# A change to a kernel

A Trainium2 kernel in raw Bass. Each change is traced through the code before it is run; then its result is given, and at the end why.

## The inputs

The reference program's inputs, by name, type and shape:

~~~text
x: float32 [16, 128, 256]
cond_2048: float32 [16, 256]
L0_cond_coupling: float32 [256, 256]
L0_cond_bias: float32 [256]
L0_ffn_W_router: float32 [8, 256]
L0_ffn_W_sgate: float32 [1, 256]
L0_ffn_Ws_gate_up: float32 [256, 1408]
L0_ffn_Ws_down: float32 [704, 256]
L0_ffn_We_gate_up: float32 [8, 256, 352]
L0_ffn_We_down: float32 [8, 176, 256]
~~~

## The kernel

This version passes the check below. Parts that the changes do not touch are left out, as marked.

~~~python
import math
import numpy as np
from contextlib import ExitStack
import concourse.bass as bass
from concourse import mybir
F32 = mybir.dt.float32
F16 = mybir.dt.float16
BF16 = mybir.dt.bfloat16
U32 = mybir.dt.uint32
ALU = mybir.AluOpType
ACT = mybir.ActivationFunctionType
AX = mybir.AxisListType
P = 128
B, T, N = 16, 128, 256
KC = N // P
CB = KC * B
STEPS = 8
BLOCKS = T // STEPS
TOK = STEPS * B
STAGES = 4 * STEPS
E, I_MOE, I_SH = 8, 176, 704
F = E * I_MOE + I_SH
TILES = -(-F // P)
FP = TILES * P
GROUP = 4
UPS = 3
GROUPS = -(-TILES // GROUP)
DT, EPSILON, ALPHA, BETA, CLAMP = 0.01, 0.08, 0.7, 0.8, 20.0
C = [0.5 * DT, 0.5 * DT, DT, DT / 6.0]
SHIFT = ALPHA / BETA
A1 = C[0] * EPSILON
PB = A1 * BETA
PG = A1 * C[0]
W3 = 11184811 / 2.0 ** 25
W1 = 1.0 - 2.0 * W3
P_IN_Q = [1.0 - PB, 2.0 * (1.0 - PB + PB ** 2), (1.0 - 2.0 * PB + 2.0 * PB ** 2 - 2.0 * PB ** 3) / 3.0]
P_NEXT = 1.0 - PB / 3.0 * (6.0 - 6.0 * PB + 4.0 * PB ** 2 - 2.0 * PB ** 3)
Q_NEXT = [PG / 3.0 * x for x in (1.0 - 2.0 * PB + 2.0 * PB ** 2 - 2.0 * PB ** 3, 2.0 - 2.0 * PB + 2.0 * PB ** 2,
# ... lines 39 to 44 left out
R4_Q3 = 2.0 * W3 - 2.0 * PG / 3.0
assert np.float32(R3_Q1) == 1.0
SQUARE = math.sqrt(C[0] / 3.0)
THIRD = [c / 3.0 for c in C]
LINEAR = [C[0] + 1.0, C[1], C[2], C[3] + W1]
def err(z):
    return float(np.float32(z)) - z
R4_SUM = float(np.float32(R4_Q1)) * (1.0 + float(np.float32(R4_Q2 / R4_Q1)) + float(np.float32(R4_Q3 / R4_Q1)))
LINEAR[3] -= (R4_SUM - (R4_Q1 + R4_Q2 + R4_Q3) + R4_Q2 * err(LINEAR[0]) + R4_Q3 * (err(R2_Q1) + err(LINEAR[1]))
              + LINEAR[3] * (err(LINEAR[2]) + err(R3_Q2)))
P_LOW, P_HIGH = [C[0] * (c - SHIFT) / Q_NEXT[0] for c in (-CLAMP, CLAMP)]
P_IN_V1 = -P_IN_Q[0] * Q_NEXT[0] / R2_Q1
P_IN_Y3 = -P_IN_Q[1] * Q_NEXT[0]
P_IN_Y4 = -P_IN_Q[2] * Q_NEXT[0] / R4_Q1
UP_AT = [(3, 3), (4, 4), (6, 6), (7, 7), (9, 10), (11, 11), (12, 12), (13, 13), (15, 15), (16, 16), (18, 19),
         (20, 20), (22, 22), (23, 24), (26, 26), (27, 28), (29, 29)]
SILU_AT = [u[1] + 1 for u in UP_AT]
HIDE_AT = [5, 8, 11, 12, 13, 14, 15, 18, 19, 20, 21, 22, 25, 26, 29, 30, 31]
TURN_AT = 13
SPREAD_AT = [14, 17, 21, 25, 30]
COPY_AT = [SPREAD_AT[j // GROUP] + 1 + (j % GROUP) // 2 for j in range(TILES)]
WEIGH_AT = [16, 17, 18, 20, 21, 22, 24, 25, 26, 28, 29, 30, 34, 37, 38, 40, 41]
POOL_AT = {0, 1, 3, 10, 11, 12, *WEIGH_AT}
DOWN_AT = [17, 18, 19, 21, 23, 24, 25, 27, 28, 30, 31, 33, 37, 40, 41, 42, 46]
FINISH_AT = [STAGES + 16, STAGES + 17]
assert len(UP_AT) == len(HIDE_AT) == len(DOWN_AT) == len(WEIGH_AT) == TILES and len(SPREAD_AT) == GROUPS
assert all(h > s for h, s in zip(HIDE_AT, SILU_AT))
assert all(w >= max(s, c) and d > w for w, s, c, d in zip(WEIGH_AT, HIDE_AT, COPY_AT, DOWN_AT))
assert DOWN_AT[-1] < FINISH_AT[0] and FINISH_AT[-1] <= STAGES + DOWN_AT[0]
def units(st):
    halves = sum(u.count(st) for u in UP_AT)
    downs = DOWN_AT.count(st) + DOWN_AT.count(st + STAGES) + (st == 0)
    return 6 * halves + 8 * downs + 4 * SPREAD_AT.count(st)
WARM = [min(6, max(0, 11 - units(st))) for st in range(STAGES)]
W_PARTS = 8
W_COLS = KC * 2 * F // W_PARTS
SUM_AT = 7
MOST_AT = SUM_AT + W_PARTS
HI_AT = MOST_AT + 5
LO_AT = ([HI_AT + 1] + [s for s in range(HI_AT + 2, STAGES) for _ in range(2)]
         + [STAGES + s for s in (0, 1, 2, 3, 4, 6, 7, 9, 10, 16, 17, 23, 24)])
assert len(LO_AT) == 2 * TILES and all(s > HI_AT + i // 2 for i, s in enumerate(LO_AT))
W_STEPS = 7
HALF = STEPS // 2
X_FIRST = [15, 16]
X_AT = [1, 3]
SPLIT_FIRST = [2, 5]
SPLIT_NEXT = [17, 18, 19, 20]
SPLIT_AT = [23, 24, 27, 28]
ROUTE_OPS = 8
ROUTE_AT = {2: (1,), 3: (2,), 6: (3,), 7: (4,), 9: (6,), 10: (7,)}
ROUTE_MID = {1: (0,)}
ROUTE_LATE = {7: (5,)}
def program(nc, x, cond, coupling, bias, w_up, w_down, w_route, identity, spread, iota, e_base, out):
    ctx = ExitStack()
    with ctx:
        def sb(name, shape, dt=F32):
            return ctx.enter_context(nc.sbuf_tensor(name, shape, dt))
        def pb(name):
            return ctx.enter_context(nc.psum_tensor(name, [P, 512], F32))
        def sem(name):
            return ctx.enter_context(nc.semaphore(name))
# ... lines 107 to 114 left out
        sel = sb("sel", [96, FP], BF16)
        iota_s = sb("iota_s", [P, E])
        e_s = sb("e_s", [P, E])
        ones = sb("ones", [P, P])
# ... lines 119 to 131 left out
        c_un = sb("c_un", [P, 4])
        q_trace = sb("q_trace", [P, KC, STEPS, B])
        q_raw = sb("q_raw", [P, KC, B])
        q_in = [None] + [sb(f"q{k}", [P, KC, B]) for k in (2, 3, 4)]
        p_first = sb("p_first", [P, KC, B])
        p_now = sb("p_now", [P, KC, B])
        p_sum = sb("p_sum", [P, KC, B])
        th_hi = sb("th_hi", [P, KC, B], F16)
        th_lo = sb("th_lo", [P, KC, B], F16)
        square = sb("square", [P, KC, B])
        cubic = sb("cubic", [P, KC, B])
        force = sb("force", [P, KC, B])
        v1 = sb("v1", [P, KC, B])
        y3 = sb("y3", [P, KC, B])
        y4 = sb("y4", [P, KC, B])
        y42 = sb("y42", [P, KC, B])
        rest3 = sb("rest3", [P, KC, B])
        rest4 = sb("rest4", [P, KC, B])
        q_hi = sb("q_hi", [P, KC, TOK], F16)
        q_lo = sb("q_lo", [P, KC, TOK], F16)
        logit = sb("logit", [P, E + 1])
        top = sb("top", [P, 1])
# ... lines 154 to 156 left out
        which = sb("which", [P, 8], U32)
        which_f = sb("which_f", [P, 2])
        total = sb("total", [P, 1])
        share = sb("share", [P, 1])
        prob = sb("prob", [P, 2])
        first = sb("first", [P, E])
        second = sb("second", [P, E])
        gate_t = sb("gate_t", [P, 1])
        comb = sb("comb", [P, E + 1])
# ... lines 166 to 172 left out
        coup_ps = pb("coup_ps")
        route_ps = pb("route_ps")
        up_ps = [pb(f"up_ps{i}") for i in range(UPS)]
        down_ps = pb("down_ps")
        th_ps = pb("th_ps")
        square_ps = pb("square_ps")
        th, square_first = [ps[:, 0:CB].rearrange("p (m b) -> p m b", m=KC) for ps in (th_ps, square_ps)]
        comb_tp = route_ps[0:96, 64:128].bitcast(BF16)
        in_cf = sem("in_cf")
        in_core = sem("in_core")
        in_const = sem("in_const")
        in_x = sem("in_x")
        in_w = sem("in_w")
# ... lines 186 to 198 left out
        q_ready = sem("q_ready")
        q_clipped = sem("q_clipped")
        hi_ready = sem("hi_ready")
        tanh_ready = sem("tanh_ready")
        squared = sem("squared")
        lo_ready = sem("lo_ready")
        summands = sem("summands")
        cubed = sem("cubed")
        p_summed = sem("p_summed")
        y4_ready = sem("y4_ready")
        parted = sem("parted")
        q_split = sem("q_split")
        logits_ready = sem("logits_ready")
        routed = sem("routed")
        exp_ready = sem("exp_ready")
        gate_ready = sem("gate_ready")
        prob_ready = sem("prob_ready")
        turned = sem("turned")
        turned_copied = sem("turned_copied")
# ... lines 218 to 221 left out
        hidden_ready = sem("hidden_ready")
        weighed = sem("weighed")
        down_ready = sem("down_ready")
        out_ready = sem("out_ready")
        stored = sem("stored")
        SETUP_V = 12
        PARTS = 7
        block = ctx.enter_context(nc.Block())
        def q0_of(i):
            return q_trace[:, :, (i - 1) % STEPS, :]
        def blocks(block_of):
            for b in range(BLOCKS):
                block_of(b)
        def ffn_stages(b, st):
            return [(f, at) for f, at in ((b - 2, st + STAGES), (b - 1, st)) if 0 <= f < BLOCKS]
        def tail_stages():
            return [x for st in range(FINISH_AT[-1] + 1) for x in ffn_stages(BLOCKS, st)]
        @block.sync
        def _(sync):
            sync.dma_start(cf[:], coupling).then_inc(in_cf, 16)
            sync.dma_start(ident[:], identity).then_inc(in_cf, 16)
            sync.dma_start(bias_s[:], bias).then_inc(in_core, 16)
            sync.dma_start(xs[:, 0:STEPS], x[:, 0:STEPS]).then_inc(in_x, 16)
            sync.dma_start(q_raw[:], cond).then_inc(in_core, 16)
            sync.dma_start(q_trace[:, :, STEPS - 1, :], cond).then_inc(in_core, 16)
            sync.dma_start(p_first[:], cond).then_inc(in_core, 16)
            sync.dma_start(wf[:], w_up).then_inc(in_w, 16)
            sync.dma_start(xs[:, STEPS:T], x[:, STEPS:T]).then_inc(in_x, 16)
            sync.dma_start(wr[:], w_route).then_inc(in_const, 16)
            sync.dma_start(iota_s[:], iota).then_inc(in_const, 16)
            sync.dma_start(e_s[:], e_base).then_inc(in_const, 16)
            sync.dma_start(sel[:], spread).then_inc(in_const, 16)
            sync.dma_start(wd[:, 0:TILES - 1, :], w_down[0:(TILES - 1) * P, :].rearrange(
                "(j p) n -> p j n", p=P)).then_inc(in_wd, 16)
            sync.dma_start(wd[0:F % P, TILES - 1, :], w_down[(TILES - 1) * P:F, :]).then_inc(in_wd, 16)
            def store(f):
                sync.wait_ge(out_ready, KC * (f + 1))
                sync.dma_start(out[:, :, bass.ts(f, TOK)], out_s[:]).then_inc(stored, 16)
            for f in range(BLOCKS):
                store(f)
            sync.wait_ge(stored, 16 * BLOCKS)
        w_flat = wf[:].rearrange("p k h f -> p (k h f)")
        hidden_flat = hidden[:].rearrange("p j t -> p (j t)")
        def upper(x, steps):
            return x[:, steps].rearrange("p t m b -> p (t m b)").bitcast(BF16)[:, 1::2]
        def flat(x, steps):
            return x[:, steps].rearrange("p t m b -> p (t m b)")
        def w_tile(j):
            cols = slice(j * P, min(F, (j + 1) * P))
            return (wf[:].rearrange("p k h f -> p (k h) f")[:, :, cols],
                    w16[:, 0].rearrange("p k h f -> p (k h) f")[:, :, cols],
                    w16[:, 1].rearrange("p k h f -> p (k h) f")[:, :, cols])
        @block.scalar
        def _(act):
            act.wait_ge(zeroed, 2)
            nc.scalar.activation(gate_t[:], gate_t[:], ACT.Silu)
            act.wait_ge(in_core, 4 * 16)
            nc.scalar.activation(bias_c[:], bias_s[:], ACT.Copy, bias=-SHIFT, scale=1.0).then_inc(setup_a, 1)
            act.wait_ge(setup_a, 1)
            def bias_x(b, m):
                act.wait_ge(in_x, 32 if b else 16)
                nc.scalar.activation(xb[:, bass.ts(b, STEPS), m, :], xs[:, bass.ts(b, STEPS), m, :],
                                     ACT.Identity, bias=bias_c[:, m:m + 1], scale=1.0).then_inc(x_biased, 1)
            for m in range(KC):
                bias_x(0, m)
            def prepare(n):
                if SUM_AT <= n < SUM_AT + W_PARTS:
                    act.wait_ge(in_w, 16)
                    part = n - SUM_AT
                    if part:
                        act.wait_ge(w_summed, part)
                    nc.scalar.activation(hidden_flat[:, 0:W_COLS], w_flat[:, bass.ts(part, W_COLS)], ACT.Abs,
                                         accum_out=w_sum[:, part:part + 1]).then_inc(w_summed, 1)
                if HI_AT <= n < HI_AT + TILES:
                    act.wait_ge(w_scaled, W_STEPS)
                    w, w_hi, _ = w_tile(n - HI_AT)
                    nc.scalar.mul(w_hi, w, scale[:, 1:2]).then_inc(w_hi_ready, 1)
                b, st = n // STAGES, n % STAGES
                for m, at in enumerate(X_AT if b else X_FIRST):
                    if st == at and b + 1 < BLOCKS:
                        bias_x(b + 1, m)
            def tanh(b, st):
                if st % 4:
                    q = q_in[st % 4]
                else:
                    q = q_raw
                if isinstance(b, int) and b == 0 and st == 0:
                    act.wait_ge(in_core, 4 * 16)
                else:
                    act.wait_ge(q_ready, b * STAGES + st)
                nc.scalar.activation(th_hi[:], q[:], ACT.Tanh).then_inc(hi_ready, 1)
                nc.scalar.activation(th, q[:], ACT.Tanh).then_inc(tanh_ready, 1)
                if st % 4 == 0:
                    t = (b * STAGES + st) // 4
                    if t:
                        act.wait_ge(q_clipped, t)
                    nc.scalar.activation(square_first, q0_of(st // 4), ACT.Square, scale=SQUARE).then_inc(squared, 1)
            def ffn(f, st):
                if st == 0:
                    act.wait_ge(q_clipped, (f + 1) * STEPS)
                    if not (isinstance(f, int) and f == 0):
                        act.wait_ge(up_ready, f * TILES)
                    nc.scalar.copy(q_hi[:], q_trace[:].rearrange("p m t b -> p m (t b)")).then_inc(q_split, 1)
                if st == 2:
                    act.wait_ge(routed, f * ROUTE_OPS + 1)
                    nc.scalar.activation(gate_t[:], logit[:, E:E + 1], ACT.Tanh, scale=0.5).then_inc(gate_ready, 1)
                if st == 7:
                    act.wait_ge(routed, f * ROUTE_OPS + 5)
                    nc.scalar.mul(prob[:], best[:, 0:2], share[:, 0:1]).then_inc(prob_ready, 1)
                if st in (11, 12):
                    act.wait_ge(parted, f * PARTS + (3, 5)[st - 11])
                    if st == 11:
                        nc.scalar.copy(comb3[:, 0, 0:E + 1], comb[:]).then_inc(parted, 1)
                    else:
                        nc.scalar.copy(comb3[:, 1, 0:E + 1], comb_r[:]).then_inc(parted, 1)
                if st == TURN_AT + 1:
                    act.wait_ge(turned, f + 1)
                    nc.scalar.copy(comb_t[:], comb_tp).then_inc(turned_copied, 1)
                for j in range(TILES):
                    if SILU_AT[j] == st:
                        act.wait_ge(up_ready, f * TILES + j + 1)
                        if not (isinstance(f, int) and f * TILES + j < 4):
                            act.wait_ge(hidden_ready, f * TILES + j - 3)
                        nc.scalar.activation(act_s[:, j % 4, :], up_ps[(f * TILES + j) % UPS][:, 0:TOK], ACT.Silu,
                                             scale=unscale[:, 1:2]).then_inc(silu_ready, 1)
                    if COPY_AT[j] == st:
                        act.wait_ge(spread_ready, f * GROUPS + j // GROUP + 1)
                        if not (isinstance(f, int) and f == 0):
                            act.wait_ge(weighed, f * TILES + j - TILES + 1)
                        nc.scalar.copy(comb_s[:, j, :], route_ps[:, (j % GROUP) * TOK:(j % GROUP + 1) * TOK]
                                       ).then_inc(comb_copied, 1)
            def one_block(b):
                for st in range(STAGES):
                    tanh(b, st)
                    prepare(b * STAGES + st)
                    for f, at in ffn_stages(b, st):
                        ffn(f, at)
            blocks(one_block)
# ... lines 360 to 362 left out
        def _(pe):
            def turn(col):
                return nc.tensor.matmul(route_ps[0:1, 0:P], most[:, col:col + 1], ident[:], start=True, stop=True)
            def widen(col):
                return nc.tensor.matmul(route_ps[:, 0:1], ones[0:1, :], most1[0:1, col:col + 1], start=True,
                                        stop=True)
# ... lines 369 to 372 left out
            widen(0).then_inc(setup_t, 1)
            def prepare(n):
                if n == MOST_AT:
                    pe.wait_ge(w_scaled, 1)
                    turn(1).then_inc(w_turned, 1)
                if n == MOST_AT + 1:
                    pe.wait_ge(w_scaled, 2)
                    widen(1).then_inc(w_turned, 1)
            def couple(b, st):
                n = b * STAGES + st
                if n == 0:
                    pe.wait_ge(setup_v, 10)
# ... lines 385 to 393 left out
                if n > STAGES:
                    for _ in range(WARM[st - 1]):
                        nc.tensor.matmul(coup_ps[:, 2 * P:3 * P], c16[:, 0, 0, 0:P], c16[:, 0, 0, 0:P],
                                         start=False, stop=True, skip_group_check=True)
                pe.wait_ge(hi_ready, n + 1)
                for part in range(2):
                    for m in range(KC):
                        for k in range(KC):
                            nc.tensor.matmul(coup_ps[:, m * B:(m + 1) * B], c16[:, part, k, m * P:(m + 1) * P],
                                             th_hi[:, k, :], start=False, stop=False, skip_group_check=True)
                pe.wait_ge(lo_ready, b * STAGES + st + 1)
                for m in range(KC):
                    for k in range(KC):
                        last = nc.tensor.matmul(coup_ps[:, m * B:(m + 1) * B], c16[:, 0, k, m * P:(m + 1) * P],
                                                th_lo[:, k, :], start=False, stop=True, skip_group_check=True)
                last.then_inc(summands, 1)
            def ffn(f, st):
                first_block = isinstance(f, int) and f == 0
                if st == 0:
                    pe.wait_ge(q_clipped, (f + 1) * STEPS)
                    if not first_block:
                        pe.wait_ge(comb_copied, f * TILES)
                    for k in range(KC):
                        last = nc.tensor.matmul(route_ps[:, 0:E + 1], q_trace[:, k, :, :], wr[:, k, :],
                                                start=k == 0, stop=k == KC - 1)
                    last.then_inc(logits_ready, 1)
                if st == TURN_AT:
                    pe.wait_ge(parted, (f + 1) * PARTS)
                    if first_block:
                        pe.wait_ge(ident_cast, 1)
                    nc.tensor.transpose(comb_tp, comb3[:].rearrange("p a b -> p (a b)"), ident_b[:]
                                        ).then_inc(turned, 1)
                for g in range(GROUPS):
                    if SPREAD_AT[g] == st:
                        if g == 0:
                            pe.wait_ge(turned_copied, f + 1)
                        else:
                            pe.wait_ge(comb_copied, f * TILES + g * GROUP)
                        tiles = range(g * GROUP, min(TILES, (g + 1) * GROUP))
                        for j in tiles:
                            last = nc.tensor.matmul(route_ps[:, (j % GROUP) * TOK:(j % GROUP + 1) * TOK],
                                                    sel[:, j * P:(j + 1) * P], comb_t[:], start=True, stop=True)
                        last.then_inc(spread_ready, 1)
                for j in range(TILES):
                    for h in range(2):
                        if UP_AT[j][h] == st:
                            if j == h == 0:
                                pe.wait_ge(q_split, (KC + 1) * (f + 1))
                            if h == 0:
                                if first_block:
                                    pe.wait_ge(w_hi_ready, j + 1)
                                    pe.wait_ge(w_lo_ready, 2 * (j + 1))
                                if not (first_block and j < UPS):
                                    pe.wait_ge(hidden_ready, f * TILES + j - UPS + 1)
                            n = 0
                            for k in range(KC):
                                for part, q in ((0, q_hi), (0, q_lo), (1, q_hi)):
                                    last = nc.tensor.matmul(
                                        up_ps[(f * TILES + j) % UPS][:, h * TOK:(h + 1) * TOK],
                                        w16[:, part, k, h, j * P:(j + 1) * P], q[:, k, :],
                                        start=n == 0, stop=n == 3 * KC - 1)
                                    n += 1
                            if h:
                                last.then_inc(up_ready, 1)
                for j in range(TILES):
                    if DOWN_AT[j] == st:
                        pe.wait_ge(weighed, f * TILES + j + 1)
                        if j == 0 and not first_block:
                            pe.wait_ge(out_ready, KC * f)
                        for m in range(KC):
                            last = nc.tensor.matmul(down_ps[:, m * TOK:(m + 1) * TOK],
                                                    wd[:, j, m * P:(m + 1) * P], hidden[:, j, :],
                                                    start=j == m == 0, stop=j == TILES - 1,
                                                    skip_group_check=True)
                        last.then_inc(down_ready, 1)
            def one_block(b):
                for st in range(STAGES):
                    couple(b, st)
                    prepare(b * STAGES + st)
                    if b == 1 and st == 0:
                        pe.wait_ge(in_wd, 2 * 16)
                        pe.wait_ge(in_const, 4 * 16)
                    for f, at in ffn_stages(b, st)[::-1]:
                        ffn(f, at)
                    if b == 0 and st >= STAGES // 2:
                        for _ in range(8):
                            nc.tensor.matmul(up_ps[0][:, 0:P], c16[:, 0, 0, 0:P], c16[:, 0, 0, 0:P], start=True,
                                             stop=True)
# ... lines 482 to 485 left out
        def _(dve):
            done = [0]
            def step(ins):
                done[0] += 1
                ins.then_inc(setup_v, 1)
                dve.wait_ge(setup_v, done[0])
# ... lines 492 to 516 left out
            for x in range(5):
                step(power(x, 0))
            step(nc.vector.tensor_scalar(c16[:, 0], cf[:], scale[:, 0:1], None, ALU.mult))
            step(nc.vector.scalar_tensor_tensor(c16[:, 1], cf[:], scale[:, 0:1], c16[:, 0], ALU.mult,
                                                ALU.subtract))
            step(nc.vector.tensor_scalar(ident_u[:], ident[:], scale[:, 0:1], None, ALU.mult))
            for k in (0, 2, 3):
                last = nc.vector.tensor_scalar(c_un[:, k:k + 1], unscale[:, 0:1], C[k], None, ALU.mult)
            step(last)
            dve.wait_ge(in_core, 4 * 16)
            step(nc.vector.tensor_scalar(p_now[:], p_first[:], SHIFT, C[0] / Q_NEXT[0], ALU.subtract, ALU.mult))
            assert done[0] == SETUP_V
            def split_x(b, part):
                first = b * STEPS + part // 2 * HALF
                steps = slice(first, first + HALF)
                if part % 2 == 0:
                    dve.wait_ge(x_biased, KC * (b + 1))
                    op = nc.vector.scalar_tensor_tensor(flat(x_rest, steps), flat(xb, steps), 1.0,
                                                        upper(xb, steps), ALU.mult, ALU.subtract)
                else:
                    dve.wait_ge(x_split, 4 * b + part)
                    op = nc.vector.scalar_tensor_tensor(flat(x_low, steps), flat(x_rest, steps), 1.0,
                                                        upper(x_rest, steps), ALU.mult, ALU.subtract)
                op.then_inc(x_split, 1)
            split_x(0, 0)
            split_x(0, 1)
            def prepare(n):
                if n == 2:
                    nc.vector.tensor_copy(ident_b[:], ident[:]).then_inc(ident_cast, 1)
                if n == MOST_AT:
                    dve.wait_ge(w_summed, W_PARTS)
                    nc.vector.reduce_sum(most[:, 1:2], w_sum[:], AX.X).then_inc(w_scaled, 1)
                if n == MOST_AT + 1:
                    dve.wait_ge(w_turned, 1)
                    nc.vector.reduce_max(most1[0:1, 1:2], route_ps[0:1, 0:P], AX.X).then_inc(w_scaled, 1)
                if n == MOST_AT + 2:
                    dve.wait_ge(w_turned, 2)
                if MOST_AT + 2 <= n < MOST_AT + 5:
                    for x in ((0, 1), (2, 3), (4,))[n - MOST_AT - 2]:
                        if x:
                            dve.wait_ge(w_scaled, x + 2)
                        power(x, 1).then_inc(w_scaled, 1)
                b, st = n // STAGES, n % STAGES
                if b == 0 and st in SPLIT_FIRST:
                    split_x(0, 2 + SPLIT_FIRST.index(st))
                at = SPLIT_AT if b else SPLIT_NEXT
                if b + 1 < BLOCKS and st in at:
                    split_x(b + 1, at.index(st))
                for i, at in enumerate(LO_AT):
                    if at == n:
                        w, w_hi, w_lo = [x[:, KC * (i % 2):KC * (i % 2 + 1)] for x in w_tile(i // 2)]
                        if i % 2 == 0:
                            dve.wait_ge(w_hi_ready, i // 2 + 1)
                        nc.vector.scalar_tensor_tensor(w_lo, w, scale[:, 1:2], w_hi, ALU.mult, ALU.subtract
                                                       ).then_inc(w_lo_ready, 1)
            def scan_stage(b, st, slot, mid, late):
                i, k = st // 4, st % 4
                n = b * STAGES + st
                t = b * STEPS + i
                q = q_in[k][:] if k else q0_of(i)
                def add(out, q, factor, to):
                    return nc.vector.scalar_tensor_tensor(out, q, factor, to, ALU.mult, ALU.add)
                def add_to_p():
                    add(p_sum[:], q, Q_NEXT[k] / Q_NEXT[0], p_sum[:]).then_inc(p_summed, 1)
                if k == 0 and t:
                    dve.wait_ge(q_ready, n)
                    if i == 1 and b:
                        dve.wait_ge(q_split, (KC + 1) * b)
                    nc.vector.tensor_scalar(q, q_raw[:], CLAMP, -CLAMP, ALU.min, ALU.max).then_inc(q_clipped, 1)
                if k == 0:
                    prepare(n)
                    slot()
                elif k == 1:
                    add(y3[:], p_now[:], P_IN_Y3, q0_of(i))
                elif k == 2:
                    add(rest3[:], q_in[1][:], R3_Q2, y3[:])
                else:
                    dve.wait_ge(y4_ready, t + 1)
                    add(rest4[:], q_in[2][:], R4_Q3 / R4_Q1, y42[:])
                if k:
                    dve.wait_ge(q_ready, n)
                    nc.vector.scalar_tensor_tensor(square[:], q, THIRD[k], q, ALU.mult, ALU.mult).then_inc(squared, 1)
                    add_to_p()
                    dve.wait_ge(squared, n + 1)
                    nc.vector.scalar_tensor_tensor(cubic[:], square[:], LINEAR[k], q, ALU.subtract, ALU.mult
                                                   ).then_inc(cubed, 1)
                mid()
                dve.wait_ge(tanh_ready, n + 1)
                nc.vector.tensor_tensor(th_lo[:], th, th_hi[:], ALU.subtract).then_inc(lo_ready, 1)
                if k == 0:
                    dve.wait_ge(squared, n + 1)
                    nc.vector.scalar_tensor_tensor(cubic[:], square_first, LINEAR[k], q, ALU.subtract, ALU.mult
                                                   ).then_inc(cubed, 1)
                    add(p_sum[:], p_now[:], P_NEXT, q)
                dve.wait_ge(cubed, n + 1)
                rest, factor = ((p_now, -Q_NEXT[0]), (v1, R2_Q1), (rest3, 1.0), (rest4, R4_Q1))[k]
                nc.vector.scalar_tensor_tensor(force[:], rest[:], factor, cubic[:], ALU.mult, ALU.subtract
                                               ).then_inc(summands, 1)
                if k == 0:
                    add(v1[:], p_now[:], P_IN_V1, q)
                elif k == 1:
                    add(y4[:], p_now[:], P_IN_Y4, q0_of(i))
                elif k == 2:
                    add(y42[:], q_in[1][:], R4_Q2 / R4_Q1, y4[:]).then_inc(y4_ready, 1)
                else:
                    dve.wait_ge(p_summed, t * 3 + 3)
                    nc.vector.tensor_scalar(p_now[:], p_sum[:], P_HIGH, P_LOW, ALU.min, ALU.max)
                if k:
                    prepare(n)
                    slot()
                late()
                dve.wait_ge(summands, 2 * (n + 1))
                nc.vector.scalar_tensor_tensor(
                    q_raw[:] if k == 3 else q_in[k + 1][:], coup_ps[:, 0:CB].rearrange("p (m b) -> p m b", m=KC),
                    c_un[:, (0, 0, 2, 3)[k]:(0, 0, 2, 3)[k] + 1], force[:], ALU.mult, ALU.add
                ).then_inc(q_ready, 1)
            def route(f, r):
                if r:
                    dve.wait_ge(routed, f * ROUTE_OPS + r)
                if r == 0:
                    dve.wait_ge(logits_ready, f + 1)
                    op = nc.vector.tensor_copy(logit[:], route_ps[:, 0:E + 1])
                elif r == 1:
                    op = nc.vector.reduce_max(top[:], logit[:, 0:E], AX.X)
                elif r == 2:
                    op = nc.vector.tensor_scalar(shifted[:], logit[:, 0:E], top[:, 0:1], None, ALU.subtract)
                elif r == 3:
                    dve.wait_ge(exp_ready, f + 1)
                    nc.vector.reduce_sum(total[:], expo[:], AX.X)
                    op = nc.vector.max(best[:], expo[:])
                elif r == 4:
                    nc.vector.reciprocal(share[:], total[:])
                    op = nc.vector.max_index(which[:], best[:], expo[:])
                elif r == 5:
                    op = nc.vector.tensor_copy(which_f[:], which[:, 0:2])
                else:
                    rank, one_hot = r - 6, (first, second)[r - 6]
                    if rank == 0:
                        dve.wait_ge(prob_ready, f + 1)
                        if f == 0:
                            dve.wait_ge(in_const, 4 * 16)
                    op = nc.vector.tensor_scalar(one_hot[:], iota_s[:], which_f[:, rank:rank + 1],
                                                 prob[:, rank:rank + 1], ALU.is_equal, ALU.mult)
                op.then_inc(routed, 1)
            def finish_chunk(f, m):
                dve.wait_ge(down_ready, TILES * (f + 1))
                if f:
                    dve.wait_ge(stored, 16 * f)
                nc.vector.tensor_tensor(
                    out_s[:, m, :].rearrange("p (t b) -> p t b", t=STEPS),
                    down_ps[:, m * TOK:(m + 1) * TOK].rearrange("p (t b) -> p t b", t=STEPS),
                    xs[:, bass.ts(f, STEPS), m, :], ALU.add).then_inc(out_ready, 1)
            def ffn(f, st):
                for r in ROUTE_AT.get(st, ()):
                    route(f, r)
                for j in range(TILES):
                    if HIDE_AT[j] == st:
                        dve.wait_ge(silu_ready, f * TILES + j + 1)
                        if f:
                            dve.wait_ge(down_ready, f * TILES + j - TILES + 1)
                        nc.vector.tensor_tensor(hidden[:, j, :], act_s[:, j % 4, :],
                                                up_ps[(f * TILES + j) % UPS][:, TOK:2 * TOK], ALU.mult
                                                ).then_inc(hidden_ready, 1)
                if st in FINISH_AT:
                    finish_chunk(f, FINISH_AT.index(st))
            def ffn_mid(f, st):
                for r in ROUTE_MID.get(st, ()):
                    route(f, r)
            def ffn_late(f, st):
                for r in ROUTE_LATE.get(st, ()):
                    route(f, r)
            def one_block(b):
                for st in range(STAGES):
                    def slot(st=st):
                        for f, at in ffn_stages(b, st):
                            ffn(f, at)
                    def mid(st=st):
                        for f, at in ffn_stages(b, st):
                            ffn_mid(f, at)
                    def late(st=st):
                        for f, at in ffn_stages(b, st):
                            ffn_late(f, at)
                    scan_stage(b, st, slot, mid, late)
            blocks(one_block)
            dve.wait_ge(q_ready, BLOCKS * STAGES)
            nc.vector.tensor_scalar(q_trace[:, :, STEPS - 1, :], q_raw[:], CLAMP, -CLAMP, ALU.min, ALU.max
                                    ).then_inc(q_clipped, 1)
            for f, at in tail_stages():
                ffn(f, at)
                ffn_mid(f, at)
                ffn_late(f, at)
        @block.gpsimd
        def _(pool):
            pool.wait_ge(setup_v, SETUP_V)
            def ffn(f, st):
                if st < KC:
                    pool.wait_ge(q_split, (KC + 1) * f + 1)
                    nc.gpsimd.tensor_tensor(q_lo[:, st], q_trace[:, st].rearrange("p t b -> p (t b)"), q_hi[:, st],
                                            ALU.subtract).then_inc(q_split, 1)
                if st == 3:
                    pool.wait_ge(routed, f * ROUTE_OPS + 3)
                    if f == 0:
                        pool.wait_ge(in_const, 4 * 16)
                    nc.gpsimd.tensor_tensor(expo[:], e_s[:], shifted[:], ALU.pow).then_inc(exp_ready, 1)
                if st == 10:
                    pool.wait_ge(routed, (f + 1) * ROUTE_OPS)
                    pool.wait_ge(gate_ready, f + 1)
                    nc.gpsimd.tensor_tensor(comb[:, 0:E], first[:], second[:], ALU.add).then_inc(parted, 1)
                    nc.gpsimd.tensor_scalar(comb[:, E:E + 1], gate_t[:], 0.5, 0.5, ALU.mult, ALU.add
                                            ).then_inc(parted, 1)
                    pool.wait_ge(parted, f * PARTS + 2)
                    nc.gpsimd.tensor_scalar(comb[:], comb[:], unscale[:, 1:2], None, ALU.mult).then_inc(parted, 1)
                if st == 11:
                    pool.wait_ge(parted, f * PARTS + 4)
                    nc.gpsimd.tensor_tensor(comb_r[:], comb[:], comb3[:, 0, 0:E + 1], ALU.subtract
                                            ).then_inc(parted, 1)
                if st == 12:
                    pool.wait_ge(parted, f * PARTS + 6)
                    nc.gpsimd.tensor_tensor(comb3[:, 2, 0:E + 1], comb_r[:], comb3[:, 1, 0:E + 1],
                                            ALU.subtract).then_inc(parted, 1)
                for j in range(TILES):
                    if WEIGH_AT[j] == st:
                        pool.wait_ge(hidden_ready, f * TILES + j + 1)
                        pool.wait_ge(comb_copied, f * TILES + j + 1)
                        nc.gpsimd.tensor_tensor(hidden[:, j, :], hidden[:, j, :], comb_s[:, j, :], ALU.mult
                                                ).then_inc(weighed, 1)
            def one_block(b):
                for st in range(STAGES):
                    for f, at in ffn_stages(b, st):
                        if at in POOL_AT:
                            pool.wait_ge(summands, 2 * (b * STAGES + st + 1))
                            ffn(f, at)
            blocks(one_block)
            for f, at in tail_stages():
                ffn(f, at)
def kernel(x, cond_2048, L0_cond_coupling, L0_cond_bias, L0_ffn_W_router, L0_ffn_W_sgate,
           L0_ffn_Ws_gate_up, L0_ffn_Ws_down, L0_ffn_We_gate_up, L0_ffn_We_down):
# ... lines 754 to 757 left out
    def features_first(w):
        w = np.asarray(w)
        return np.ascontiguousarray(w.reshape(KC, P, *w.shape[1:]).swapaxes(0, 1))
# ... lines 761 to 770 left out
    arrays = {
# ... lines 772 to 780 left out
        "iota": np.tile(np.arange(E, dtype=np.float32), (P, 1)),
# ... lines 782 to 784 left out
    args = {n: nc.dram_tensor(f"in_{n}", a.shape, mybir.dt.from_np(a.dtype), kind="ExternalInput").ap()
            for n, a in arrays.items()}
    out = nc.dram_tensor("out_0", (P, KC, T * B), F32, kind="ExternalOutput").ap()
# ... lines 788 to 792 left out
~~~

## The check

Each version is built for the chip and then run in the instruction-level simulator with its race detector on. The run must end, and the outputs must be finite and agree with the reference within bounds. A version can fail by a data race, a semaphore race, a deadlock, NaN or inf, wrong values, a read of memory that it has not written, or a refusal by the build. The simulator fills memory that was never written with NaN and refuses most reads of bytes that still belong to an earlier tile. The race detector takes semaphore waits and drains, with what follows from them, as order. Queue order serves between TensorE's matmuls and transposes, except in the row-tile case below; on another engine it does not order a compute instruction's write after an earlier compute instruction's read, whatever the distance. It also counts as data races, when nothing orders them, two engines on one PSUM bank and 32-partition quadrant, reads included; two matmuls from different row tiles of one tiling mode into one bank and quadrant; and two Pool instructions in which different Q7 cores both read or both write the same 16 partitions, the cores being counted from each operand's start partition. A wait on an engine's compute instruction covers its earlier compute instructions. Most reads of SBUF or PSUM bytes last written under another tensor's name are refused, padding included.

## Change 1, to the kernel above

~~~diff
--- before.py
+++ after.py
@@ -56,20 +56,20 @@
 P_IN_V1 = -P_IN_Q[0] * Q_NEXT[0] / R2_Q1
 P_IN_Y3 = -P_IN_Q[1] * Q_NEXT[0]
 P_IN_Y4 = -P_IN_Q[2] * Q_NEXT[0] / R4_Q1
-UP_AT = [(3, 3), (4, 4), (6, 6), (7, 7), (9, 10), (11, 11), (12, 12), (13, 13), (15, 15), (16, 16), (18, 19),
-         (20, 20), (22, 22), (23, 24), (26, 26), (27, 28), (29, 29)]
+UP_AT = [(2, 2), (3, 3), (4, 4), (6, 6), (8, 8), (9, 10), (11, 11), (12, 12), (13, 13), (15, 15), (16, 16), (17, 18),
+         (20, 20), (22, 22), (23, 24), (26, 26), (27, 28)]
 SILU_AT = [u[1] + 1 for u in UP_AT]
-HIDE_AT = [5, 8, 11, 12, 13, 14, 15, 18, 19, 20, 21, 22, 25, 26, 29, 30, 31]
+HIDE_AT = [4, 7, 8, 10, 11, 12, 13, 14, 15, 18, 19, 21, 22, 25, 26, 29, 30]
 TURN_AT = 13
 SPREAD_AT = [14, 17, 21, 25, 30]
 COPY_AT = [SPREAD_AT[j // GROUP] + 1 + (j % GROUP) // 2 for j in range(TILES)]
-WEIGH_AT = [16, 17, 18, 20, 21, 22, 24, 25, 26, 28, 29, 30, 34, 37, 38, 40, 41]
-POOL_AT = {0, 1, 3, 10, 11, 12, *WEIGH_AT}
-DOWN_AT = [17, 18, 19, 21, 23, 24, 25, 27, 28, 30, 31, 33, 37, 40, 41, 42, 46]
+WEIGH_AT = [17, 18, 19, 21, 22, 23, 25, 26, 27, 29, 30, 31, 32, 37, 38, 39, 42]
+POOL_AT = {1, 2, 3, 9, 11, 12, *WEIGH_AT}
+DOWN_AT = [18, 19, 21, 23, 24, 25, 27, 28, 29, 30, 31, 33, 37, 39, 41, 42, 46]
 FINISH_AT = [STAGES + 16, STAGES + 17]
 assert len(UP_AT) == len(HIDE_AT) == len(DOWN_AT) == len(WEIGH_AT) == TILES and len(SPREAD_AT) == GROUPS
 assert all(h > s for h, s in zip(HIDE_AT, SILU_AT))
-assert all(w >= max(s, c) and d > w for w, s, c, d in zip(WEIGH_AT, HIDE_AT, COPY_AT, DOWN_AT))
+assert all(w > max(s, c) and d > w for w, s, c, d in zip(WEIGH_AT, HIDE_AT, COPY_AT, DOWN_AT))
 assert DOWN_AT[-1] < FINISH_AT[0] and FINISH_AT[-1] <= STAGES + DOWN_AT[0]
 def units(st):
     halves = sum(u.count(st) for u in UP_AT)
@@ -89,12 +89,11 @@
 X_FIRST = [15, 16]
 X_AT = [1, 3]
 SPLIT_FIRST = [2, 5]
-SPLIT_NEXT = [17, 18, 19, 20]
-SPLIT_AT = [23, 24, 27, 28]
-ROUTE_OPS = 8
-ROUTE_AT = {2: (1,), 3: (2,), 6: (3,), 7: (4,), 9: (6,), 10: (7,)}
-ROUTE_MID = {1: (0,)}
-ROUTE_LATE = {7: (5,)}
+SPLIT_NEXT = [17, 19, 20]
+SPLIT_AT = [20, 24, 28]
+SPLIT_LAST = 9
+ROUTE_OPS = 6
+ROUTE_AT = {1: (0,), 2: (1,), 3: (2,), 5: (3,), 6: (4,), 8: (5,)}
 def program(nc, x, cond, coupling, bias, w_up, w_down, w_route, identity, spread, iota, e_base, out):
     ctx = ExitStack()
     with ctx:
@@ -138,8 +137,6 @@
         p_sum = sb("p_sum", [P, KC, B])
         th_hi = sb("th_hi", [P, KC, B], F16)
         th_lo = sb("th_lo", [P, KC, B], F16)
-        square = sb("square", [P, KC, B])
-        cubic = sb("cubic", [P, KC, B])
         force = sb("force", [P, KC, B])
         v1 = sb("v1", [P, KC, B])
         y3 = sb("y3", [P, KC, B])
@@ -176,7 +173,8 @@
         down_ps = pb("down_ps")
         th_ps = pb("th_ps")
         square_ps = pb("square_ps")
-        th, square_first = [ps[:, 0:CB].rearrange("p (m b) -> p m b", m=KC) for ps in (th_ps, square_ps)]
+        th, square_first, square, cubic = [ps[:, c:c + CB].rearrange("p (m b) -> p m b", m=KC) for ps, c in (
+            (th_ps, 0), (square_ps, 0), (square_ps, 2 * CB), (square_ps, 4 * CB))]
         comb_tp = route_ps[0:96, 64:128].bitcast(BF16)
         in_cf = sem("in_cf")
         in_core = sem("in_core")
@@ -225,7 +223,7 @@
         out_ready = sem("out_ready")
         stored = sem("stored")
         SETUP_V = 12
-        PARTS = 7
+        PARTS = 9
         block = ctx.enter_context(nc.Block())
         def q0_of(i):
             return q_trace[:, :, (i - 1) % STEPS, :]
@@ -329,7 +327,7 @@
                     act.wait_ge(routed, f * ROUTE_OPS + 5)
                     nc.scalar.mul(prob[:], best[:, 0:2], share[:, 0:1]).then_inc(prob_ready, 1)
                 if st in (11, 12):
-                    act.wait_ge(parted, f * PARTS + (3, 5)[st - 11])
+                    act.wait_ge(parted, f * PARTS + (5, 7)[st - 11])
                     if st == 11:
                         nc.scalar.copy(comb3[:, 0, 0:E + 1], comb[:]).then_inc(parted, 1)
                     else:
@@ -562,6 +560,8 @@
                 at = SPLIT_AT if b else SPLIT_NEXT
                 if b + 1 < BLOCKS and st in at:
                     split_x(b + 1, at.index(st))
+                if b and st == SPLIT_LAST:
+                    split_x(b, 3)
                 for i, at in enumerate(LO_AT):
                     if at == n:
                         w, w_hi, w_lo = [x[:, KC * (i % 2):KC * (i % 2 + 1)] for x in w_tile(i // 2)]
@@ -569,7 +569,7 @@
                             dve.wait_ge(w_hi_ready, i // 2 + 1)
                         nc.vector.scalar_tensor_tensor(w_lo, w, scale[:, 1:2], w_hi, ALU.mult, ALU.subtract
                                                        ).then_inc(w_lo_ready, 1)
-            def scan_stage(b, st, slot, mid, late):
+            def scan_stage(b, st, slot):
                 i, k = st // 4, st % 4
                 n = b * STAGES + st
                 t = b * STEPS + i
@@ -584,6 +584,8 @@
                         dve.wait_ge(q_split, (KC + 1) * b)
                     nc.vector.tensor_scalar(q, q_raw[:], CLAMP, -CLAMP, ALU.min, ALU.max).then_inc(q_clipped, 1)
                 if k == 0:
+                    if st == 0:
+                        add(p_sum[:], p_now[:], P_NEXT, q)
                     prepare(n)
                     slot()
                 elif k == 1:
@@ -595,23 +597,26 @@
                     add(rest4[:], q_in[2][:], R4_Q3 / R4_Q1, y42[:])
                 if k:
                     dve.wait_ge(q_ready, n)
-                    nc.vector.scalar_tensor_tensor(square[:], q, THIRD[k], q, ALU.mult, ALU.mult).then_inc(squared, 1)
+                    nc.vector.scalar_tensor_tensor(square, q, THIRD[k], q, ALU.mult, ALU.mult).then_inc(squared, 1)
                     add_to_p()
                     dve.wait_ge(squared, n + 1)
-                    nc.vector.scalar_tensor_tensor(cubic[:], square[:], LINEAR[k], q, ALU.subtract, ALU.mult
+                    nc.vector.scalar_tensor_tensor(cubic, square, LINEAR[k], q, ALU.subtract, ALU.mult
                                                    ).then_inc(cubed, 1)
-                mid()
                 dve.wait_ge(tanh_ready, n + 1)
                 nc.vector.tensor_tensor(th_lo[:], th, th_hi[:], ALU.subtract).then_inc(lo_ready, 1)
                 if k == 0:
                     dve.wait_ge(squared, n + 1)
-                    nc.vector.scalar_tensor_tensor(cubic[:], square_first, LINEAR[k], q, ALU.subtract, ALU.mult
+                    nc.vector.scalar_tensor_tensor(cubic, square_first, LINEAR[k], q, ALU.subtract, ALU.mult
                                                    ).then_inc(cubed, 1)
-                    add(p_sum[:], p_now[:], P_NEXT, q)
+                    if st:
+                        add(p_sum[:], p_now[:], P_NEXT, q)
                 dve.wait_ge(cubed, n + 1)
                 rest, factor = ((p_now, -Q_NEXT[0]), (v1, R2_Q1), (rest3, 1.0), (rest4, R4_Q1))[k]
-                nc.vector.scalar_tensor_tensor(force[:], rest[:], factor, cubic[:], ALU.mult, ALU.subtract
+                nc.vector.scalar_tensor_tensor(force[:], rest[:], factor, cubic, ALU.mult, ALU.subtract
                                                ).then_inc(summands, 1)
+                if k:
+                    slot()
+                    prepare(n)
                 if k == 0:
                     add(v1[:], p_now[:], P_IN_V1, q)
                 elif k == 1:
@@ -621,10 +626,6 @@
                 else:
                     dve.wait_ge(p_summed, t * 3 + 3)
                     nc.vector.tensor_scalar(p_now[:], p_sum[:], P_HIGH, P_LOW, ALU.min, ALU.max)
-                if k:
-                    prepare(n)
-                    slot()
-                late()
                 dve.wait_ge(summands, 2 * (n + 1))
                 nc.vector.scalar_tensor_tensor(
                     q_raw[:] if k == 3 else q_in[k + 1][:], coup_ps[:, 0:CB].rearrange("p (m b) -> p m b", m=KC),
@@ -647,16 +648,8 @@
                 elif r == 4:
                     nc.vector.reciprocal(share[:], total[:])
                     op = nc.vector.max_index(which[:], best[:], expo[:])
-                elif r == 5:
+                else:
                     op = nc.vector.tensor_copy(which_f[:], which[:, 0:2])
-                else:
-                    rank, one_hot = r - 6, (first, second)[r - 6]
-                    if rank == 0:
-                        dve.wait_ge(prob_ready, f + 1)
-                        if f == 0:
-                            dve.wait_ge(in_const, 4 * 16)
-                    op = nc.vector.tensor_scalar(one_hot[:], iota_s[:], which_f[:, rank:rank + 1],
-                                                 prob[:, rank:rank + 1], ALU.is_equal, ALU.mult)
                 op.then_inc(routed, 1)
             def finish_chunk(f, m):
                 dve.wait_ge(down_ready, TILES * (f + 1))
@@ -679,59 +672,51 @@
                                                 ).then_inc(hidden_ready, 1)
                 if st in FINISH_AT:
                     finish_chunk(f, FINISH_AT.index(st))
-            def ffn_mid(f, st):
-                for r in ROUTE_MID.get(st, ()):
-                    route(f, r)
-            def ffn_late(f, st):
-                for r in ROUTE_LATE.get(st, ()):
-                    route(f, r)
             def one_block(b):
                 for st in range(STAGES):
                     def slot(st=st):
                         for f, at in ffn_stages(b, st):
                             ffn(f, at)
-                    def mid(st=st):
-                        for f, at in ffn_stages(b, st):
-                            ffn_mid(f, at)
-                    def late(st=st):
-                        for f, at in ffn_stages(b, st):
-                            ffn_late(f, at)
-                    scan_stage(b, st, slot, mid, late)
+                    scan_stage(b, st, slot)
             blocks(one_block)
             dve.wait_ge(q_ready, BLOCKS * STAGES)
             nc.vector.tensor_scalar(q_trace[:, :, STEPS - 1, :], q_raw[:], CLAMP, -CLAMP, ALU.min, ALU.max
                                     ).then_inc(q_clipped, 1)
             for f, at in tail_stages():
                 ffn(f, at)
-                ffn_mid(f, at)
-                ffn_late(f, at)
         @block.gpsimd
         def _(pool):
             pool.wait_ge(setup_v, SETUP_V)
             def ffn(f, st):
-                if st < KC:
+                if 1 <= st <= KC:
                     pool.wait_ge(q_split, (KC + 1) * f + 1)
-                    nc.gpsimd.tensor_tensor(q_lo[:, st], q_trace[:, st].rearrange("p t b -> p (t b)"), q_hi[:, st],
+                    m = st - 1
+                    nc.gpsimd.tensor_tensor(q_lo[:, m], q_trace[:, m].rearrange("p t b -> p (t b)"), q_hi[:, m],
                                             ALU.subtract).then_inc(q_split, 1)
                 if st == 3:
                     pool.wait_ge(routed, f * ROUTE_OPS + 3)
                     if f == 0:
                         pool.wait_ge(in_const, 4 * 16)
                     nc.gpsimd.tensor_tensor(expo[:], e_s[:], shifted[:], ALU.pow).then_inc(exp_ready, 1)
-                if st == 10:
+                if st == 9:
                     pool.wait_ge(routed, (f + 1) * ROUTE_OPS)
+                    pool.wait_ge(prob_ready, f + 1)
                     pool.wait_ge(gate_ready, f + 1)
+                    for rank, one_hot in enumerate((first, second)):
+                        nc.gpsimd.tensor_scalar(one_hot[:], iota_s[:], which_f[:, rank:rank + 1],
+                                                prob[:, rank:rank + 1], ALU.is_equal, ALU.mult).then_inc(parted, 1)
+                    pool.wait_ge(parted, f * PARTS + 2)
                     nc.gpsimd.tensor_tensor(comb[:, 0:E], first[:], second[:], ALU.add).then_inc(parted, 1)
                     nc.gpsimd.tensor_scalar(comb[:, E:E + 1], gate_t[:], 0.5, 0.5, ALU.mult, ALU.add
                                             ).then_inc(parted, 1)
-                    pool.wait_ge(parted, f * PARTS + 2)
+                    pool.wait_ge(parted, f * PARTS + 4)
                     nc.gpsimd.tensor_scalar(comb[:], comb[:], unscale[:, 1:2], None, ALU.mult).then_inc(parted, 1)
                 if st == 11:
-                    pool.wait_ge(parted, f * PARTS + 4)
+                    pool.wait_ge(parted, f * PARTS + 6)
                     nc.gpsimd.tensor_tensor(comb_r[:], comb[:], comb3[:, 0, 0:E + 1], ALU.subtract
                                             ).then_inc(parted, 1)
                 if st == 12:
-                    pool.wait_ge(parted, f * PARTS + 6)
+                    pool.wait_ge(parted, f * PARTS + 8)
                     nc.gpsimd.tensor_tensor(comb3[:, 2, 0:E + 1], comb_r[:], comb3[:, 1, 0:E + 1],
                                             ALU.subtract).then_inc(parted, 1)
                 for j in range(TILES):
@@ -744,7 +729,7 @@
                 for st in range(STAGES):
                     for f, at in ffn_stages(b, st):
                         if at in POOL_AT:
-                            pool.wait_ge(summands, 2 * (b * STAGES + st + 1))
+                            pool.wait_ge(hi_ready, b * STAGES + st + 1)
                             ffn(f, at)
             blocks(one_block)
             for f, at in tail_stages():
~~~

### Trace

1. Hunks in order.
- UP_AT, HIDE_AT, WEIGH_AT, DOWN_AT, POOL_AT retimed; one assert tightened to `w > max(s, c)`.
- SPLIT_NEXT and SPLIT_AT lose part 3, which moves to SPLIT_LAST = 9 (`x_split`, `x_low`); ROUTE_OPS = 6; ROUTE_AT retimed, MID and LATE removed (`routed`, `route_ps`).
- `square` and `cubic` leave SBUF for columns 64:96 and 128:160 of `square_ps`.
- PARTS = 9; ScalarE waits (5, 7) on `parted`.
- `scan_stage`: the `p_sum` start moves up at st 0; for k > 0 `slot()` and `prepare(n)` move ahead of the y4/y42/p_now update.
- One-hots `first` and `second` move from VectorE to Pool.
- Pool: `q_lo` at stages 1 and 2; the pacing wait becomes `hi_ready`.

2. Asserts. SILU_AT = 3,4,5,7,9,11,12,13,14,16,17,19,21,23,25,27,29, and each HIDE_AT entry is larger. COPY_AT = 15,15,16,16,18,18,19,19,22,22,23,23,26,26,27,27,31. WEIGH_AT exceeds max(HIDE, COPY) throughout; the tightest are j=8 (27>22), j=12 (32>26), j=15 (39>29). DOWN_AT exceeds WEIGH_AT; j=8..11 give 28>27, 30>29, 31>30, 33>31.
Recount: DOWN_AT is 18,19,21,23,24,25,27,28,29,30,31,33,37,39,41,42,46 and WEIGH_AT is 17,18,19,21,22,23,25,26,27,29,30,31,32,37,38,39,42. The pairs at j=7,8,9 are 28>26, 29>27, 30>29. All hold, and 46 < 48, 49 <= 50.

3. Bank `square_ps`: do ScalarE and VectorE meet on it? The Trainium skill, PSUM, states that two engines on one bank and quadrant collide even at disjoint columns.
- ScalarE writes `square_first` at st%4==0 after `act.wait_ge(q_ready, n)`. That increment sits on the last VectorE op of stage n-1, so the earlier `square`, `cubic` and `force` accesses are covered.
- At k==0 VectorE touches the bank only after `dve.wait_ge(squared, n + 1)`.
- Every such op has one PSUM input and writes fp32, which is legal.
- `cubic` write at stage n after the `force` read at n-1: for k>0 it follows `wait_ge(q_ready, n)`, and for k==0, t>0 the same wait.
No conflict on this bank.

4. The moved `add(p_sum, p_now, P_NEXT, q)` at st==0. It sits directly after `tensor_scalar(q, q_raw[:], CLAMP, ...).then_inc(q_clipped, 1)`. Here q = `q0_of(0)` = `q_trace[:, :, 7, :]`.
- b=0, st=0: t=0, so there is no clip. `q_trace` slot 7 came by DMA and `in_core` 64 was waited. `p_now` is covered by `step`. Clean.
- b=1, st=0 (n=32, t=8): the clip writes `q_trace[:, :, 7, :]`, and the next VectorE instruction reads the same bytes as its second input. Is there a wait between them? None. `dve.wait_ge(q_ready, 32)` comes before the clip, and the `q_split` wait applies only to i==1.
- In the old position the read followed `dve.wait_ge(squared, n + 1)`. ScalarE raises that count only after `act.wait_ge(q_clipped, t)`, so the read was ordered after the clip. That chain now comes after the read.
- The Trainium skill, VectorE: DVE Perf Modes, reports that a back-to-back same-engine read-after-write without a semaphore read stale data on trn2. It adds that a semaphore or one intervening op removes this. Here neither stands between the two.
- The check takes waits and drains as order, and among compute instructions queue order only between TensorE's matmuls and transposes, except in the row-tile case.
The read at n=32 is unordered after the clip's write, at every block from 1 to 15.

5. `route(f, 0)` moved from `mid()` to `slot()` of stage 1, still behind `logits_ready` f+1. PE's logits need `q_clipped` (f+1)*8 from stage 0, so no cycle forms. The `routed` counts are: ScalarE +1 at st 2 (r0, stage 1), Pool +3 at st 3 (r2, stage 3), ScalarE +5 at st 7 (r4, stage 6), Pool (f+1)*6 at st 9 (r5, stage 8). r3 at stage 5 waits `exp_ready` from Pool st 3, which is paced by `hi_ready` of stage 3. All are reachable.

6. `q_lo` against the overwrite of `q_trace`. VectorE at st=4 waits `q_split` 3b before clipping into slot 0. Pool's increments come at stages 1 and 2, after `hi_ready` n+1 and ScalarE's `q_hi` copy at stage 0.
- PE at UP (2,2) waits `q_split` 3(f+1) after `couple(b, 2)`. Pool needs only `hi_ready` of stage 2, which does not depend on PE's ffn.
- `q_lo` rewrite after PE's reads for f-1: the `q_hi` copy waits `up_ready` f*17, and Pool waits on that copy.
Both directions are closed.

7. Cycle test on UP, SILU and HIDE. UP j waits `hidden_ready` j-2, that is HIDE of j-3. j=3 at stage 6 needs HIDE0 at 4; j=4 at 8 needs HIDE1 at 7; j=5 at 9 needs HIDE2 at 8; j=6 at 11 needs HIDE3 at 10; j=7 at 12 needs 11; j=11 at 17 needs 15; j=12 at 20 needs 18; j=14 at 23 needs 21; j=16 at 27 needs 25. Each HIDE lies at an earlier stage. SILU j waits HIDE j-4, earlier still.
For f=0, UP0 at n=34 needs `w_lo_ready` 2, issued from n=21. UP j needs the 2j+2 lows. LO_AT gives 21 entries by n=31, then 32,33,34,35,36,38,39,41,42,48,49,55,56. j=10 (n=48) needs 22; j=16 (n=59) needs 34 at n=56. Satisfied.

8. `parted`, per block: Pool st 9 adds 2+2+1 = 5, ScalarE st 11 waits 5 and gives 6, Pool waits 6 and gives 7, ScalarE waits 7 and gives 8, Pool waits 8 and gives 9, PE waits 9(f+1). The one-hots read `iota_s` (`in_const` waited at st 3 of f=0), `which_f` (`routed`) and `prob` (`prob_ready`), all in SBUF over 128 partitions. The Trainium skill does not say whether `is_equal` with pointer scalars is accepted on Pool.

9. `split_x(b, 3)` at st 9 waits `x_split` 4b+3, reached by part 2 at stage 28 of the previous block (stage 20 for b=1). The readers of `x_low` are in the left-out lines of `couple`. By `HALF` = 4 the steps concerned start at stage 16; the wait itself cannot be seen.

10. `slot()` and `prepare(n)` ahead of the y42/p_now updates add no hazard. `p_now` is written at k==3 before the `q_ready` op, and its read at the next st 0 follows `wait_ge(q_ready, n)`. `p_sum` at st 0 is written after `p_now`'s read of it under the same wait. The old `summands` wait on Pool ordered no data that is not also held by `hidden_ready`, `comb_copied`, `routed` or `parted`.

11. Weighing. The asserts hold, the counts close and no cycle appears. The fault shown by the printed lines is step 4: the clip of `q_trace[:, :, 7, :]` at n=32, read by the very next VectorE instruction, with the former `squared` chain no longer in front of it. It occurs on every schedule. A build refusal of the Pool one-hot would come earlier, but nothing printed shows one. The forecast is a data race at the start of block 1.

Verdict before the run: it fails with a data race (chance of passing: 20 in 100).

### Result

The version failed with a data race.

~~~text
RaceCondition: Single-core race (core 0)
READ(q_trace) without proper synchronization with prior op WRITE(q_trace) which is DVE instruction #304, but this READ is only synchronized with DVE instructions through #303.
Prior Instruction I-18937 : DVE TensorScalarPtr wait:S[q_ready]>=32 out=[dt.float32@q_trace_set+112:[[256, 128], [128, 2], [1, 16]]] in=[dt.float32@q_raw_set:[[32, 128], [1, 32]], 20, -20] op0=AluOpType.min reverse0=False op1=AluOpType.max reverse1=False apply_transpose=False is_tensor_scalar_addr=False is_scalar_tensor_tensor=False is_tensor_tensor_scan=False negate_second_output=False  update:S[q_clipped]++1
Current Instruction I-18938 : DVE TensorScalarPtr out=[dt.float32@p_sum_set:[[32, 128], [1, 32]]] in=[dt.float32@p_now_set:[[32, 128], [1, 32]], 0.9993602047563164, dt.float32@q_trace_set+112:[[256, 128], [128, 2], [1, 16]]] op0=AluOpType.mult reverse0=False op1=AluOpType.add reverse1=False apply_transpose=False is_tensor_scalar_addr=False is_scalar_tensor_tensor=True is_tensor_tensor_scan=False negate_second_output=False 
~~~

## Trying a fix

Step 4 found this fault. I-18937, DVE #304, is the clip into q_trace at n=32, and I-18938 is the moved p_sum add, synchronized only through #303. The repair supplies a wait on q_clipped for t, here 8, directly before that add.

~~~diff
--- before.py
+++ after.py
@@ -586,4 +586,6 @@
                 if k == 0:
                     if st == 0:
+                        if t:
+                            dve.wait_ge(q_clipped, t)
                         add(p_sum[:], p_now[:], P_NEXT, q)
                     prepare(n)
~~~

The clip for t raises q_clipped to t, so the wait covers the write before the add reads it; t=0 has no clip and skips it. Only VectorE increments q_clipped, and the increment precedes the wait, so no deadlock arises. The recounted parted, routed and q_split chains close. The remaining risk is a fault that the first one hid, likely in the left-out x_split waits that the later part 3 must satisfy. A pass is the likelier result. Chance of passing: 82 in 100.

The patched version passed the check.

The pass confirms the cause: the clip for `t` is the t-th increment of `q_clipped`, and the wait puts the read after it. This cures the fault and keeps the whole change. The wait is one repair and not the only one: the add put back behind the `squared` wait would be ordered too. No other printed place needs the same mend. The patched version was not run on a chip.

## Why change 1 failed

The deciding rule is the check's: outside TensorE, queue order does not put a read after an earlier write on the same engine. Before the change the `squared` chain through ScalarE stood in front of this read. Step 4 cites stale reads measured on trn2 for such neighbours, so a chip is exposed to a stale `q` in `p_sum`; this exact pair was not run on one.

The trace in hindsight. Step 4 decided it, with the right pair and the lost chain.

Step 2 first misquoted the lists: "j=8..11 give 28>27, 30>29, 31>30, 33>31". The true pairs are 29>27, 30>29, 31>30 and 33>31; the recount mended j=8. "the tightest are j=8 (27>22), j=12 (32>26), j=15 (39>29)" is false: the smallest margin is 2, at j=0 (17>15), followed by 3 at j=1 (18>15) and j=2 (19>16).

Step 3's "Every such op has one PSUM input" is inexact: the op that writes `square` reads only `q`, from SBUF. The count is at most one, which is legal.

Step 6's claim that `hi_ready` of stage 2 "does not depend on PE's ffn" is too wide. It needs `q_ready` of stage 1 and so `couple(b, 1)`, which is queued behind PE's ffn work of stage 0. It does not depend on the UP matmuls of stage 2, so no cycle forms.

Step 10's list of what still holds Pool's data is too short: the inputs of `q_lo` are held by `q_split`, and `gate_t` by `gate_ready`. Its conclusion about the old `summands` wait stands.

Step 9 rested on left-out lines of `couple`, and step 8 left the Pool `is_equal` open. The patched version keeps both and passes, so the build accepts that op and the check finds no fault in `split_x(b, 3)`.

To carry over. When a VectorE op is moved earlier in its queue, list the waits it jumps over and check whether one of them, even a chain through another engine, ordered it after an earlier access of the same bytes, by its own engine too. Outside TensorE, this check wants a wait or a drain that covers the write before a later read on the same engine; a wait on the writer, on a later compute instruction of that engine, or a chain through another engine that starts from one of these all serve.
